# A change to a kernel

A Trainium2 kernel in raw Bass. Each change is traced through the code before it is run; then its result is given, and at the end why.

## The inputs

From the reference program:

~~~python
kernel_name = 'mk_perceiver_d2_seqx_r4_8c0ce6'
~~~

The reference program's inputs, by name, type and shape:

~~~text
x: float32 [2, 256, 256]
ctx_1024: float32 [2, 4096, 256]
mask_1x1xSxS2_ik1: int32 [1, 1, 256, 4096]
L0_xattn_wq: float32 [256, 256]
L0_xattn_wk: float32 [256, 256]
L0_xattn_wv: float32 [256, 256]
L0_xattn_wo: float32 [256, 256]
L0_xattn_rel_bias: float32 [32, 16]
L0_attn_W_in: float32 [256, 1024]
L0_attn_conv_w: float32 [512, 1, 4]
L0_attn_conv_b: float32 [512]
L0_attn_W_x: float32 [512, 33]
L0_attn_A_log: float32 [512, 16]
L0_attn_D_param: float32 [512]
L0_attn_W_out: float32 [512, 256]
L0_ffn_W_r: float32 [256, 256]
L0_ffn_W_k: float32 [256, 256]
L0_ffn_W_v: float32 [256, 256]
L0_ffn_mu_r: float32 [256]
L0_ffn_mu_k: float32 [256]
L1_xattn_Wq: float32 [256, 256]
L1_xattn_bq: float32 [256]
L1_xattn_Wk: float32 [256, 256]
L1_xattn_bk: float32 [256]
L1_xattn_Wv: float32 [256, 256]
L1_xattn_bv: float32 [256]
L1_xattn_Wo: float32 [256, 256]
L1_xattn_bo: float32 [256]
L1_attn_time_decay: float32 [256]
L1_attn_time_first: float32 [256]
L1_attn_key_w: float32 [256, 256]
L1_attn_value_w: float32 [256, 256]
L1_attn_recep_w: float32 [256, 256]
L1_attn_out_w: float32 [256, 256]
L1_ffn_w_gate: float32 [1024, 256]
L1_ffn_w_up: float32 [1024, 256]
L1_ffn_w_down: float32 [256, 1024]
~~~

## The kernel

This version passes the check below. Parts that the changes do not touch are left out, as marked.

~~~python
from contextlib import ExitStack
import numpy as np
import concourse.bass as bass
from concourse import mybir
F32 = mybir.dt.float32
BF16 = mybir.dt.bfloat16
I32 = mybir.dt.int32
ALU = mybir.AluOpType
ACT = mybir.ActivationFunctionType
AX = mybir.AxisListType
B, T, D = 2, 256, 256
S = 4096
H, DH = 16, 16
R = B * T
RT = R // 128
KC = D // 128
CH = 512
NCH = B * S // CH
HG = 4
NG = H // HG
NT = S // 128
QT = NT // 4
VW = DH + 1
ROWS = 6 * DH
KROWS = ROWS + 3
DI = 512
DC = DI // 128
NS = 16
NB = 32
TW = 384
RW = 640
VEC = 640
# ... lines 33 to 38 left out
UNITS = 2 * HG * (S // CH)
STEPS = 2 * NG
# ... lines 41 to 46 left out
LEAD = [total(L, OWN, NT // 2) for L in range(2)]
# ... lines 48 to 56 left out
def unit(u):
    q, r = divmod(u, UNITS // 4)
    hh, r = divmod(r, 4)
    tt, c2 = divmod(r, 2)
    return q, hh, tt, 2 * q + c2
def build(nc, A, out):
    ctx = ExitStack()
    with ctx:
# ... lines 65 to 67 left out
        def sem(name):
            if name not in sems:
                sems[name] = ctx.enter_context(nc.semaphore(name))
            return sems[name]
        k_dram = [nc.dram_tensor(f"k_parts{L}", (H, 3 * DH, B * S), BF16, kind="Internal").ap() for L in range(2)]
        v_dram = [nc.dram_tensor(f"v_ones{L}", (NG, 128, B * NT * HG * VW), F32, kind="Internal").ap() for L in range(2)]
        q_dram = [nc.dram_tensor(f"q_parts{L}", (3, H * DH, R), BF16, kind="Internal").ap() for L in range(2)]
        bias_dram = nc.dram_tensor("bias_vectors", (H, 128 + 2 * VEC), F32, kind="Internal").ap()
        x = sb("x", [128, RT, D], F32)
        xn = sb("xn", [128, RT, D], F32)
        xnT = sb("xnT", [128, KC, R], F32)
        wo_pad = sb("wo_pad", [128, NG, D], F32)
        identf = sb("identf", [128, 128], F32)
        identb = sb("identb", [128, 128], BF16)
        zsel = sb("zsel", [128, HG], F32)
# ... lines 83 to 97 left out
        acoef = sb("acoef", [128, DC * NS], F32)
        Kz = [sb(f"Kz{b}", [128, HG, S], BF16) for b in range(B)]
        Tz = sb("Tz", [128, H * 3 * CH], BF16)
        Vz = sb("Vz", [128, B, NT * HG * VW], F32)
        Qz = sb("Qz", [128, H * R], BF16)
        Pz = sb("Pz", [128, 8960], F32)
        OT = sb("OT", [128, NG, R], F32)
        PS = ctx.enter_context(nc.psum_tensor("PS", [128, 8, 512], F32))
        K0, K1 = (Kz[b][:, :, :].rearrange("p h s -> p (h s)").bitcast(F32) for b in range(B))
        Vf = Vz[:, :, :].rearrange("p a b -> p (a b)")
        Qf = Qz[:, :].bitcast(F32)
        OTf = OT[:, :, :].rearrange("p g r -> p (g r)")
# ... lines 110 to 117 stand in the diff
        def kres(half):
# ... lines 119 to 139 stand in the diff
        qf = [tile3(K1, 0, 2, R), tile3(Pz, 2048, 2, R)]
        qr = [tile3(K1, 1024, 2, R), tile3(Pz, 3072, 2, R)]
        qpart = [[tile3(z, o + 512 * a, 2, R // 2).bitcast(BF16) for a in range(3)] for z, o in ((K1, 2048), (Qf, 0))]
        bo_row = Pz[:, 8640:8896]
        maskall = Tz[:, 0:4 * S]
        masks = Tz[:, 0:2 * S].rearrange("p (t s) -> p t s", t=2)
        maskTs = Tz[:, 2 * S:4 * S].rearrange("p (i t) -> p i t", i=NT)
        gateq = Tz[:, 4 * S:4 * S + KC * FI].rearrange("p (k n) -> p k n", k=KC)
        upq = Tz[:, 4 * S + KC * FI:4 * S + 2 * KC * FI].rearrange("p (k n) -> p k n", k=KC)
        downq = Tz[:, 4 * S + 2 * KC * FI:4 * S + 2 * KC * FI + FC * D].rearrange("p (k n) -> p k n", k=FC)
        maski = [Pz[:, 4096 + 1024 * s:5120 + 1024 * s].bitcast(I32) for s in range(2)]
        XW = T + 3
        xin = K1[:, 0:DC * B * XW].rearrange("p (m b t) -> p m b t", m=DC, b=B)
        xc = tile3(K1, 2072, DC, R)
        uu = tile3(K1, 4120, DC, R)
        dt = K1[:, 6168:6680]
        abar = [PS[:, 2 + m_ % 2, :] for m_ in range(DC)]
        dbx = [tile3(Vf, 2048, DC, R), tile3(K1, 2072, DC, R)]
        res = tile3(Qf, 0, DC, R)
# ... lines 159 to 161 left out
        hc = tile3(OTf, 0, DC, R)
        bcp = Tz[0:96, 24064:24576]
        bt32 = Pz[0:32, 8320:8576].bitcast(BF16)
        yg = tile3(K1, 0, DC, R)
        xcd = hc
        ysum = [PS[:, m_, :] for m_ in range(2)] + \
            [Tz[:, 4 * S + 1024 * m_:4 * S + 1024 * m_ + 1024].bitcast(F32) for m_ in range(2)]
        xr = tile3(Vf, 0, KC, R)
        xk = tile3(Vf, 1024, KC, R)
        rg = tile3(Vf, 2048, RT, D)
        ka = tile3(Qf, 0, KC, R)
        kq = tile3(Qf, 1024, KC, R)
        gated = tile3(Qf, 2048, RT, D)
# ... lines 175 to 184 left out
            i_.then_inc(sem("dve_chain"), 1)
        def settle(e):
            e.wait_ge(sem("dve_chain"), chain[0])
        def link(e, i_):
# ... lines 189 to 195 stand in the diff
        def kv_store(e, L, i, s):
            c = 2 * i + s
            for half in range(2):
                e.wait_ge(sem(f"kv_lo{half}"), c + NCH * L + 2)
                for part in range(3):
                    dst = k_dram[L].rearrange("h (a d) s -> h a d s", a=3)[8 * half:8 * half + 8, part, :, bass.ds(c * CH, CH)]
# ... lines 202 to 216 stand in the diff
                    between(2 * half)
                e.wait_ge(sem("kv_vcopied"), 4 * c + 2 * half + 2)
# ... lines 219 to 225 stand in the diff
                    between(2 * half + 1)
        def kv_value_tile(s, half, st):
# ... lines 228 to 233 stand in the diff
                e.wait_ge(sem(f"kv_kstored{s}"), 96 * (i + NCH // 2 * L + 1))
            e.wait_ge(sem(f"kv_kps{half}"), c + 1)
            e.activation(kb(s, half, 0), PS[:, 4 + half, :], ACT.Identity,
                         bias=col(CBK + half) if L else 0.0).then_inc(sem(f"kv_hi{half}"), 1)
        def kv_act_values(e, L, i, s, half):
            c = 2 * i + s + NCH * L
            if half == 0:
                e.wait_ge(sem(f"kv_vstored{s}"), 16 * (i + NCH // 2 * L + 1))
# ... lines 242 to 258 stand in the diff
                if between and half == 0:
                    between(0)
                e.wait_ge(sem(f"kv_hi{half}"), c + 1)
                e.wait_ge(sem(f"kv_lo{half}"), c + 1)
                if L == 0:
                    e.tensor_tensor(kres(half), PS[:, 4 + half, :], kb(s, half, 0), ALU.subtract)\
                        .then_inc(sem(f"kv_res{half}"), 1)
                else:
                    e.scalar_tensor_tensor(out=kres(half), in0=PS[:, 4 + half, :], scalar=col(CBK + half),
                                           in1=kb(s, half, 0), op0=ALU.add, op1=ALU.subtract)\
# ... lines 269 to 280 stand in the diff
            c = 2 * i + s + NCH * L
            for half in range(2):
                e.wait_ge(sem(f"kv_mid{half}"), c + 1)
                e.tensor_tensor(kb(s, half, 2), kres(half), kb(s, half, 1), ALU.subtract)\
                    .then_inc(sem(f"kv_lo{half}"), 1)
        def kv_begin(e, L):
            for s in range(2):
# ... lines 288 to 294 stand in the diff
                e.sem_inc(sem(f"kv_lo{half}"), 1)
            e.sem_inc(sem("kv_vcopied"), 2)
            for s in range(2):
                e.sem_inc(sem(f"kv_kstored{s}"), 96)
                e.sem_inc(sem(f"kv_vstored{s}"), 16)
# ... lines 300 to 328 left out
        def ln_pe(e, k):
            for r in range(RT):
                e.wait_ge(sem("ln_norm"), RT * k + r + 1)
                for c in range(KC):
                    m = e.transpose(PS[:, c, r * 128:r * 128 + 128], xn[:, r, c * 128:c * 128 + 128], identf[:, :])
                    if r == RT - 1:
                        m.then_inc(sem("ln_tps"), 1)
            if k:
                keep_busy(e, 5)
        def ln_act(e, k):
            e.wait_ge(sem("ln_tps"), 2 * k + 1)
            e.activation(xnT[:, 0, :], PS[:, 0, :], ACT.Identity).then_inc(sem("ln_T"), 1)
        def q_pe(e, L, k):
            e.wait_ge(sem("ln_T"), 2 * (k + 1))
            e.wait_ge(sem(f"ld_wq{L}"), 16)
            for half in range(2):
                for c in range(KC):
                    m = e.matmul(PS[:, 2 + half, :], wq[L][:, c, half * 128:half * 128 + 128], xnT[:, c, :],
                                 start=(c == 0), stop=(c == KC - 1))
                m.then_inc(sem("q_ps"), 1)
        def q_dve(e, L):
            for half in range(2):
# ... lines 351 to 353 left out
                else:
                    mark(e.tensor_scalar(qf[L][:, half, :], PS[:, 2 + half, :], col(CBQ + half), float(DH) ** -0.5,
# ... lines 356 to 363 left out
        def q_store(e, L):
            for part in range(3):
                e.wait_ge(sem("q_part"), 3 * L + part + 1)
                e.dma_start(q_dram[L][part].rearrange("(h p) r -> p h r", h=2), qpart[L][part])\
                    .then_inc(sem("q_stored"), 16)
        def q_load(e, L, g):
            e.wait_ge(sem("q_stored"), 3 * 16 * (L + 1))
            for rows, part in enumerate([0, 0, 0, 1, 1, 2]):
                to = Qz[DH * rows:DH * rows + DH, HG * R * g:HG * R * g + HG * R].rearrange("p (h r) -> p h r", h=HG)
                of = q_dram[L][part, HG * DH * g:HG * DH * g + HG * DH, :].rearrange("(h d) r -> d h r", d=DH)
                e.dma_start(to, of).then_inc(sem(f"q_loaded{g}"), 16)
# ... lines 375 to 377 left out
        def at_step(L, g, b, scale, more=0):
            return at_group(g, 2 * scale, (2 * NG * L + b) * scale + more)
        def at_load_keys(e, L, g, b, q):
            w = S // 4
            for rows in (3 * DH, 2 * DH, DH):
                r0 = {3: 0, 2: 3, 1: 5}[rows // DH] * DH
                src = k_dram[L][bass.ds(at_group(g, HG), HG), 0:rows, b * S + q * w:b * S + q * w + w]
                e.dma_start(Kz[b][r0:r0 + rows, :, q * w:q * w + w], src.rearrange("h r s -> r h s"))\
                    .then_inc(sem(f"at_k{b}{q}"), 16)
        def at_load_values(e, L, g, b, q):
            w = QT * HG * VW
            o = b * NT * HG * VW + q * w
            src = v_dram[L][bass.ds(at_group(g, 1), 1), :, o:o + w].rearrange("g p w -> (g p) w")
            e.dma_start(Vz[:, b, q * w:q * w + w], src).then_inc(sem(f"at_v{b}{q}"), 16)
        def at_load(e, L, g, b, also=None):
            for q in range(4):
                e.wait_ge(sem("at_pv"), at_step(L, g, b, NT, QT * (q + 1) + 4 - 2 * NT))
                at_load_keys(e, L, g, b, q)
                at_load_values(e, L, g, b, q)
# ... lines 397 to 402 left out
        def at_count(L, k, scale, more=0):
            return (STEPS * L + k) * scale + more
        def at_pe_unit(e, L, k, u, bank=None):
            g, b = divmod(k, 2)
            q, hh, tt, c = unit(u)
            if u % (UNITS // 4) == 0:
                e.wait_ge(sem(f"at_k{b}{q}"), 48 * (NG * L + g + 1))
# ... lines 410 to 417 left out
            o = (HG * g + hh) * R + b * T + tt * 128
            e.matmul(PS[:, unit_bank(L, k, u) if bank is None else bank, :], Qz[0:ROWS, o:o + 128],
                     Kz[b][0:ROWS, hh, c * CH:c * CH + CH], start=True, stop=True).then_inc(sem("at_unit"), 1)
        def at_pe_rows(e, L, k):
            e.wait_ge(sem("at_mparts"), at_count(L, k, 1, 1))
            e.wait_ge(sem("at_seen"), at_count(L, 0, UNITS, rows_before(L, k) + 1))
            for hh in range(HG):
                p0 = 96 - 32 * (hh // 2)
                for tt in range(2):
                    o = (hh % 2) * T + tt * 128
                    m = e.matmul(PS[p0:p0 + 3, rows_bank(L, k), o:o + 128], mparts[:, :, 2 * hh + tt], identb[:, :],
                                 start=True, stop=True)
            m.then_inc(sem("at_rows"), 1)
        def at_pe_scores(e, L, k, i):
            g, b = divmod(k, 2)
            if i == 0:
                e.wait_ge(sem("at_qrows"), at_count(L, k, 2, 2))
            e.wait_ge(sem("at_exp"), at_count(L, k, NT, i + 1))
            for hh in range(HG):
                bank = 2 * (i % 2) + hh // 2
                o = (hh % 2) * T
                if L == 1 and hh % 2 == 0 and (i % 2 or i < 2):
# ... lines 440 to 442 left out
                elif L == 1 and hh == 0:
                    e.wait_ge(sem("at_masked"), at_count(0, k, NT // 2 - 1, i // 2))
                q = (HG * g + hh) * R + b * T
                m = e.matmul(PS[:, bank, o:o + T], Kz[b][0:KROWS, hh, i * 128:i * 128 + 128], Qz[0:KROWS, q:q + T],
                             start=(L == 0), stop=True, skip_group_check=True)
            m.then_inc(sem("at_scores"), 1)
        def at_pe_values(e, L, k, i):
            g, b = divmod(k, 2)
# ... lines 451 to 457 stand in the diff
                m = e.matmul(PS[32 * hh:32 * hh + VW, 6, 0:T], Vz[:, b, o:o + VW],
                             probs(i)[:, hh * T:hh * T + T], start=(i == 0), stop=(i == NT - 1),
                             skip_group_check=True)
            m.then_inc(sem("at_pv"), 1)
# ... lines 462 to 464 left out
        def at_pe_step(e, L, k):
            for j in range(NT // 2):
                if j == ROWS_AT and k + 1 < STEPS:
                    at_pe_rows(e, L, k + 1)
                for part in range(2):
                    at_pe_units(e, L, k, j, part)
                    if j < NT // 2 - 1:
# ... lines 472 to 479 left out
        def at_dve_unit(e, L, k, u, bank=None):
            g, b = divmod(k, 2)
            q, hh, tt, c = unit(u)
# ... lines 483 to 486 left out
            to = mx[:, 2 * hh + tt, c:c + 1]
            if L == 0 and c == 0:
                o = RW - CH - 128 * (1 - tt)
                e.sem_inc(sem("at_turn"), 1)
                e.tensor_tensor_reduce(bjunk[:, u // 2 % 2, :], ps, bias_rows[:, hh, o:o + CH][:, ::-1], 1.0, LOWEST,
                                       ALU.add, ALU.max, to).then_inc(sem("at_seen"), 1)
            elif L == 0:
                e.tensor_reduce(to, ps, AX.X, ALU.max).then_inc(sem("at_seen"), 1)
            else:
                e.sem_inc(sem("at_turn"), 1)
                e.tensor_tensor_reduce(junk[:, u % 3, :], ps, masks[:, tt, c * CH:c * CH + CH], 1.0, LOWEST,
                                       ALU.add, ALU.max, to).then_inc(sem("at_seen"), 1)
        def at_dve_bias(e, k, i):
# ... lines 500 to 503 left out
            e.wait_ge(sem("at_scores"), at_count(0, k, NT, i + 1))
# ... lines 505 to 511 left out
        def at_dve_step(e, L, k):
            for j in range(NT // 2):
                if j == OWN and k + 1 < STEPS:
                    at_dve_top(e, L, k + 1)
                for part in range(2):
# ... lines 517 to 519 left out
                    if L == 0 and j == NT // 2 - 1 and k + 1 < STEPS:
# ... lines 521 to 534 left out
        def at_act_rows(e, L, k):
            g, b = divmod(k, 2)
            e.wait_ge(sem("at_rows"), at_count(L, k, 1, 1))
            for m_ in range(2):
                p0 = 96 - 32 * m_
                o = (HG * g + 2 * m_) * R
                to = Qz[96:99, o:o + 2 * R].rearrange("p (h r) -> p h r", h=2)
                e.activation(to[:, :, b * T:b * T + T], PS[p0:p0 + 3, rows_bank(L, k), :].rearrange("p (h t) -> p h t", h=2),
                             ACT.Identity).then_inc(sem("at_qrows"), 1)
        def at_act_out(e, L, k):
            g, b = divmod(k, 2)
            e.wait_ge(sem("at_pv"), at_count(L, k, NT, NT + 4))
            if L == 1:
                e.wait_ge(sem("wq_done"), 1)
            e.activation(OT[:, g, b * T:b * T + T], PS[:, 6, 0:T], ACT.Identity).then_inc(sem("at_ocopied"), 1)
        def at_act_step(e, L, k):
            for i in range(NT):
                if i == NT - 2 and k + 1 < STEPS:
                    at_act_rows(e, L, k + 1)
                e.wait_ge(sem("at_scores"), at_count(L, k, NT, i + 1))
                e.wait_ge(sem("at_pv"), at_count(L, k, NT, i + 1))
                if i == 2 and k == 0:
                    for s in range(2):
                        e.wait_ge(sem(f"kv_kstored{s}"), 96 * (NCH // 2 * (L + 1) + 1))
                        e.wait_ge(sem(f"kv_vstored{s}"), 16 * (NCH // 2 * (L + 1) + 1))
                if L == 0 and i < 3:
                    for half in range(2):
                        e.wait_ge(sem("at_biased"), at_count(0, k, 6, 2 * i + half + 1))
                        m = e.activation(probs(i)[:, half * 512:half * 512 + 512], PS[:, 2 * (i % 2) + half, :], ACT.Exp)
                else:
                    m = e.activation(probs(i), PS[:, 2 * (i % 2):2 * (i % 2) + 2, :].rearrange("p a n -> p (a n)"), ACT.Exp)
                m.then_inc(sem("at_exp"), 1)
                if L == 1 and i + 2 < NT and i % 2 == 0:
                    e.wait_ge(sem("at_exp"), at_count(L, k, NT, i + 3))
                    e.activation(PS[:, 0:2, :].rearrange("p a (h t) -> p (a h) t", h=2),
                                 maskTs[:, i + 2:i + 3, :].broadcast_to([128, HG, T]), ACT.Identity)\
# ... lines 571 to 573 left out
                if i == NT - 12 and L == 1 and k == STEPS - 1:
# ... lines 575 to 580 left out
        def bias_table(g, more, width):
            of = bias_dram[bass.ds(at_group(g, HG), HG)]
            return bass.AP(of.tensor, of.offset + more, [[1, 128], [128 + 2 * VEC, HG], [1, width]])
# ... lines 584 to 587 left out
        def bias_load_cols(e, g, first=False):
            if not first:
                e.wait_ge(sem("at_biased"), at_step(0, (g[0], g[1] - 1), 1, 6, 6))
            e.dma_start(bias_cols, bias_table(g, 128 + VEC + 1, TW)).then_inc(sem("bias_cols"), 16)
        def at_load_all(e):
            with e.Fori(1, NG) as g:
                at_load(e, 1, (g, 0), 0)
                at_load(e, 1, (g, 0), 1)
        def at_load_all_and_masks(e):
            for g in range(1, NG):
# ... lines 598 to 603 left out
        def at_pe(e, L):
# ... lines 605 to 610 left out
            e.wait_ge(sem("at_ones"), B * HG * (L + 1))
# ... lines 612 to 636 left out
                for k in range(*cuts[place:place + 2]):
                    u = UNITS // 4 * (i - 4) + 8 * s + k
                    do(e, 0, 0, u, EARLY[u % 3])
            return between
# ... lines 641 to 646 stand in the diff
                e.wait_ge(sem("mask_done"), 16)
                for hh in range(HG):
                    for b in range(B):
                        at_act_ones(e, b, hh)
                table_of(e, ACT.Exp)
# ... lines 652 to 655 left out
        FIN_PARTS = [(g, 0, R) for g in range(NG - 1)] + [(NG - 1, 0, T), (NG - 1, T, R)]
        FIN_ROWS = [(g, r) for g in range(NG) for r in range(RT) if (g, r) < (NG - 1, RT // 2)]
        zwide = Tz[:, 22528:22528 + 2 * R].bitcast(F32)
        def fin_pe_sums(e, L, n):
# ... lines 660 to 662 left out
            for r in range((hi - lo) // 128):
                m = e.matmul(PS[:, 7, r * HG:r * HG + HG], OT[:, g, lo + r * 128:lo + r * 128 + 128], zsel[:, :],
# ... lines 665 to 673 left out
        def fin_pe_rows(e, L, g, r):
            e.wait_ge(sem("fin_o"), len(FIN_PARTS) * L + g + 1 + (g == NG - 1 and r >= RT // 2))
            m = e.matmul(PS[:, 4 + r // 2, (r % 2) * D:(r % 2) * D + D], OT[:, g, r * 128:r * 128 + 128],
                         wo_pad[:, g, :], start=(g == 0 and r % 2 == 0), stop=(g == NG - 1), skip_group_check=True)
            if g == NG - 1:
                m.then_inc(sem("fin_proj"), 1)
        def fin_pe_early(e, L, j):
            if j == 1:
                e.wait_ge(sem("ld_small"), 16 * 7)
# ... lines 683 to 688 left out
        def fin_pe(e, L):
# ... lines 690 to 693 left out
            for r in range(RT // 2, RT):
                fin_pe_rows(e, L, NG - 1, r)
# ... lines 696 to 730 left out
        def proj_pe(e, lhs, w, n, ready, count):
            for m_ in range(n):
                e.wait_ge(sem(ready), count + m_ + 1)
                for r in range(RT):
                    m = e.matmul(PS[:, 2 + r // 2, (r % 2) * D:(r % 2) * D + D], lhs(m_, r), w[:, m_, :],
# ... lines 736 to 744 left out
        def ssm_slots(e, slot):
            with e.Fori(0, NS // 2 - 1) as i:
# ... lines 747 to 750 left out
        def ssm_pe(e):
# ... lines 752 to 772 left out
            e.wait_ge(sem("c_dve"), 2)
# ... lines 774 to 777 left out
            def spread_b(n):
                e.wait_ge(sem("ssm_hc"), 4 * n + 4)
                e.wait_ge(sem("ssm_bcopied"), n + 1)
                e.matmul(PS[:, 7, :], bcsel[0:96, bass.ds(n, 1)].broadcast_to([96, 128]), bcp,
                         start=True, stop=True).then_inc(sem("ssm_b"), 1)
            def spread_c(n, more):
# ... lines 784 to 786 left out
                e.matmul(PS[:, 7, :], bcsel[0:96, bass.ds(n + NS, 1)].broadcast_to([96, 128]), bcp,
# ... lines 788 to 793 left out
            def slot(i, s, more=True):
# ... lines 795 to 797 left out
                kv_pe(e, 1, i, s, lambda place: spread_c(n, more) if place == 1 else None)
# ... lines 799 to 802 left out
            e.wait_ge(sem("kv_vcopied"), 8 * NCH + 2)
# ... lines 804 to 806 left out
        def ssm_act(e):
            table_of(e, ACT.Silu)
            for m_ in range(2 * DC):
                e.wait_ge(sem("ssm_in"), m_ + 1)
                bank = (2 + m_) % 4
                if m_ < DC:
                    e.activation(xin[:, m_, :, 3:XW], PS[:, bank, :].rearrange("p (b t) -> p b t", b=B),
                                 ACT.Identity).then_inc(sem("ssm_xr"), 1)
# ... lines 815 to 819 left out
            table_of(e, ACT.Exp)
# ... lines 821 to 823 left out
            e.activation(tmp2, tmp, ACT.Exp, scale=-1.0).then_inc(sem("ssm_abs"), 1)
            e.wait_ge(sem("ssm_abs"), 2)
            e.activation(tmp, tmp2, ACT.Ln, bias=1.0).then_inc(sem("ssm_ln"), 1)
            table_of(e, ACT.Exp)
            e.wait_ge(sem("ssm_dt"), 1)
            e.wait_ge(sem("c_dve"), 2)
            e.wait_ge(sem("ssm_azero"), 1)
            def copy_b(n, s):
                e.wait_ge(sem("ssm_b"), n + 1)
                e.wait_ge(sem("ssm_bfree"), 4 * (n + 1))
                e.activation(Bc[s], PS[:, 7, :], ACT.Identity).then_inc(sem("ssm_bcopied"), 1)
            def decays(n, ms):
                for m_ in ms:
                    e.wait_ge(sem("ssm_scan"), 4 * n + m_ + 1)
                    e.activation(v3(abar[m_])[:, :, 1:T], v3(dt)[:, :, 1:T], ACT.Exp,
                                 scale=acoef[:, bass.ds(n * DC + m_, 1)]).then_inc(sem("ssm_abar"), 1)
            def slot(i, s, more=True):
# ... lines 841 to 845 left out
                kv_act_values(e, 1, i, s, 0)
# ... lines 847 to 849 left out
                kv_act_mid(e, 1, i, s, 0)
                kv_act_values(e, 1, i, s, 1)
                kv_act_mid(e, 1, i, s, 1)
# ... lines 853 to 855 left out
        def ssm_pool(e):
# ... lines 857 to 868 left out
            def slot(i, s, more=True):
                if more:
                    inputs(2 * i + s + 1, 1 - s)
                kv_pool(e, 1, i, s)
# ... lines 873 to 878 left out
        def ssm_dve(e):
            e.wait_ge(sem("ssm_pad"), 1)
            for j in range(4):
                for m_ in range(DC):
                    src = xin[:, m_, :, j:j + T]
                    to = xc[:, m_, :].rearrange("p (b t) -> p b t", b=B)
                    if j == 0:
                        e.wait_ge(sem("ssm_xr"), m_ + 1)
                        e.tensor_scalar(to, src, col(CW + 4 * m_), col(CB + m_), ALU.mult, ALU.add)\
                            .then_inc(sem("ssm_conv"), 1)
                    else:
                        e.wait_ge(sem("ssm_conv"), DC * (j - 1) + m_ + 1)
                        e.scalar_tensor_tensor(out=to, in0=src, scalar=col(CW + 4 * m_ + j), in1=to,
                                               op0=ALU.mult, op1=ALU.add).then_inc(sem("ssm_conv"), 1)
            for m_ in range(DC):
                to, done = (xcd[:, m_, :], "ssm_xcd") if m_ < 2 else (ysum[m_], f"ssm_hfree{m_}")
                e.wait_ge(sem("ssm_xc"), m_ + 1)
                e.tensor_scalar(to, xc[:, m_, :], col(CD + m_), None, ALU.mult).then_inc(sem(done), 1)
# ... lines 897 to 936 left out
        def mask_load(e, p):
            if p >= 2:
                e.wait_ge(sem("mask_done"), p - 1)
            e.dma_start(maski[p % 2], A["mask_pieces"][p]).then_inc(sem(f"mask_ld{p % 2}"), 16)
# ... lines 941 to 947 left out
        def mix_dve(e):
# ... lines 949 to 962 left out
            for rr in range(RT // 2):
                e.wait_ge(sem("rows_proj"), PROJ["mix"] + 2 * rr + 2)
                e.wait_ge(sem("mix_r"), rr + 1)
                to = gated[:, 2 * rr:2 * rr + 2, :]
# ... lines 967 to 971 left out
        def mix_pe(e):
# ... lines 973 to 980 left out
            e.wait_ge(sem("kv_res1"), 2 * NCH + 1)
# ... lines 982 to 1019 left out
        def tm_dve_exponents(e, n):
            def step(i_):
                link(e, i_)
            if n == 0:
                e.wait_ge(sem("at_pv"), at_count(1, STEPS - 1, NT, 4))
# ... lines 1025 to 1052 left out
        def tm_act_decay(e):
            e.wait_ge(sem("tm_exponents"), 1)
            for t in (e1, e2, e1b, e2b):
                f = t.rearrange("p c t -> p (c t)")
                e.activation(f, f, ACT.Exp).then_inc(sem("tm_factors"), 1)
# ... lines 1058 to 1111 left out
        wst = [OTf[:, :], Pz[:, 4096:6144], Pz[:, 6144:8192]]
        WQ = [("w_down", downq), ("w_gate", gateq), ("w_up", upq)]
        wsum, wmean, wscale = fsc[:, 0:3], fsc[:, 3:6], fsc[:, 6:9]
        def wq_load(e, j):
            e.dma_start(wst[j], A[WQ[j][0]]).then_inc(sem(f"wq_ld{j}"), 16)
        def wq_act(e):
            for j in range(3):
                e.wait_ge(sem(f"wq_ld{j}"), 16)
                to = WQ[j][1].rearrange("p k n -> p (k n)")
                e.activation(to, wst[j], ACT.Abs, accum_out=wsum[:, j:j + 1]).then_inc(sem("wq_sum"), 1)
# ... lines 1122 to 1131 left out
        def wq_pe(e, j):
            e.wait_ge(sem("wq_sum"), j + 1)
            e.wait_ge(sem("kv_vcopied"), 8 * NCH + 2)
# ... lines 1135 to 1137 left out
        def wq_dve(e, j):
            e.wait_ge(sem("wq_ps"), 3)
            e.tensor_scalar(wmean[:, j:j + 1], PS[:, 6, 256 + j:257 + j], 1.0 / (D * FI), EPS, ALU.mult, ALU.max)\
# ... lines 1141 to 1144 left out
        xa = tile3(K0, 0, RT, D)
        xq = K0[:, 1024:1536].bitcast(BF16).rearrange("p (r d) -> p r d", r=RT)
        xqT = K0[:, 1536:2048].bitcast(BF16).rearrange("p (k r) -> p k r", k=KC)
        hf = [K0[:, 2048 + 1024 * r:3072 + 1024 * r] for r in range(RT)]
        ha = K0[:, 6144:7168]
        hq = [K0[:, 7168 + 512 * j:7680 + 512 * j].bitcast(BF16) for j in range(2)]
        hqT = [K1[:, 512 * j:512 * j + 512].bitcast(BF16).rearrange("p (k t) -> p k t", k=FC) for j in range(2)]
        y = tile3(Qf, 0, RT, D)
# ... lines 1153 to 1206 left out
        def ff_dve_out(e, r):
            s = r % 2
            e.wait_ge(sem("ff_down"), r + 1)
            e.scalar_tensor_tensor(out=y[:, r, :], in0=PS[:, 4 * s + 1, 0:D], scalar=dsc[:, r:r + 1], in1=x[:, r, :],
                                   op0=ALU.mult, op1=ALU.add).then_inc(sem("ff_y"), 1)
        def ff_pe(e):
# ... lines 1213 to 1229 left out
            def down(r):
# ... lines 1231 to 1247 left out
                for c in range(FC):
                    m = e.matmul(PS[:, 4 * s + 1, 0:D], hqT[s][:, c, :], downq[:, c, :], start=(c == 0), stop=(c == FC - 1))
# ... lines 1250 to 1254 left out
        def ff_act(e):
            minus_round = col(51)
            table_of(e, ACT.Silu)
            for h in range(2):
                e.wait_ge(sem("ff_clip"), h + 1)
                e.activation(xq[:, 2 * h:2 * h + 2, :], xa[:, 2 * h:2 * h + 2, :], ACT.Identity, bias=minus_round)\
                    .then_inc(sem("ff_quant"), 1)
            def hidden(r):
# ... lines 1263 to 1265 left out
                e.activation(hq[r % 2], ha, ACT.Identity, bias=minus_round).then_inc(sem("ff_quant"), 1)
# ... lines 1267 to 1277 left out
            for r in range(RT):
# ... lines 1279 to 1281 left out
                    e.wait_ge(sem("ff_down"), r - 1)
                e.activation(hqT[s].rearrange("p k t -> p (k t)"), PS[:, 4 * s, :].bitcast(BF16), ACT.Identity)\
                    .then_inc(sem("ff_hqT"), 1)
                if r + 1 < RT:
# ... lines 1286 to 1298 stand in the diff
                if i >= 2:
                    for s in range(2):
                        sp.wait_ge(sem(f"kv_kstored{s}"), 96 * i)
                    at_load_keys(sp, 0, (0, 0), (i - 2) // 4, (i - 2) % 4)
# ... lines 1303 to 1324 stand in the diff
                sp.dma_start(to, A[name]).then_inc(sem("ld_mid"), 16)
            sp.wait_ge(sem("at_ocopied"), 2 * NG + 2)
            kv_load(sp, 1, 0, 0)
            kv_load(sp, 1, 0, 1)
            sp.wait_ge(sem("fin_proj"), RT)
            for j in range(HG):
                sp.dma_start(wo_pad[32 * j:32 * j + DH, :, :], A["wo1"][j]).then_inc(sem("ld_wo1"), 16)
            with sp.Fori(0, 7) as i:
                for s in range(2):
                    kv_load_ahead(sp, 1, i, s)
# ... lines 1335 to 1337 left out
            for s in range(2):
                sp.wait_ge(sem(f"kv_kstored{s}"), 96 * 17)
                sp.wait_ge(sem(f"kv_vstored{s}"), 16 * 17)
            for name, to in (("wkey", wkey), ("wr", wr), ("wval", wval), ("bo", bo_row)):
                sp.dma_start(to, A[name]).then_inc(sem("ld_mix"), 16)
            sp.dma_start(wq[1], A["wq1"]).then_inc(sem("ld_wq1"), 16)
# ... lines 1344 to 1350 left out
            q_load(sp, 1, 0)
            for q in range(4):
                at_load_values(sp, 1, (0, 0), 0, q)
                at_load_keys(sp, 1, (0, 0), 1, q)
            for g in range(1, NG):
                q_load(sp, 1, g)
            for q in range(4):
                at_load_values(sp, 1, (0, 0), 1, q)
            at_load_all(sp)
            sp.wait_ge(sem("at_pv"), NT * (4 * NG - 1) + 4)
            for name, to in (("tm_val", wval1), ("tm_rec", wrec1), ("tm_out", wout1)):
                sp.dma_start(to, A[name]).then_inc(sem("ld_tm"), 16)
# ... lines 1363 to 1367 left out
        def _(pool):
            kv_credits(pool)
            kv_begin(pool, 0)
            at_begin(pool)
            pool.memset(nhalf[:, :], -0.5).then_inc(sem("c_pool"), 1)
            pool.memset(onesf[:, :], 1.0).then_inc(sem("c_pool"), 1)
# ... lines 1374 to 1382 stand in the diff
            ln_pool(pool, 1)
            ssm_pool(pool)
            ln_pool(pool, 2)
            ln_pool(pool, 3)
            wq_pool(pool)
            ln_pool(pool, 4)
# ... lines 1389 to 1398 stand in the diff
            act.dma_start(cols[:, 0:46], A["cols"]).then_inc(sem("ld_small"), 16)
            act.dma_start(zsel[:, :], A["zsel"]).then_inc(sem("ld_small"), 16)
            act.dma_start(bcself[:, :], A["bcsel"]).then_inc(sem("ld_small"), 16)
            act.dma_start(acoef[:, :], A["alog"]).then_inc(sem("ld_small"), 16)
# ... lines 1403 to 1419 stand in the diff
            ln_act(act, 2)
            mix_act(act)
            ln_act(act, 3)
            wq_act(act)
# ... lines 1424 to 1428 left out
        def _(dve):
            mark(dve.memset(col(51), -ROUND))
            dve.wait_ge(sem("ld_ident"), 16)
            dve.tensor_copy(identb[:, :], identf[:, :]).then_inc(sem("c_identb"), 1)
# ... lines 1433 to 1442 stand in the diff
            dve.tensor_scalar(bpad[:, 128:128 + 2 * VEC], bvec, bvec[:, 0:1], None, ALU.subtract).then_inc(sem("bias_made"), 1)
            kv_dve(dve, 0, 1, 0)
            kv_dve(dve, 0, 1, 1)
            dve.wait_ge(sem("ld_small"), 16 * 7)
# ... lines 1447 to 1460 stand in the diff
            fin_dve_early(dve, 0)
            fin_dve(dve, 0)
            ln_dve(dve, 1)
            ssm_dve(dve)
# ... lines 1465 to 1474 left out
            dve.wait_ge(sem("kv_vcopied"), 8 * NCH + 2)
# ... lines 1476 to 1480 left out
            ln_dve(dve, 4)
            tm_dve(dve)
            ln_dve(dve, 5, transposed=False)
            ff_dve(dve)
# ... lines 1485 to 1502 stand in the diff
                for s in range(2):
                    kv_pe(pe, 0, i, s, early_units(at_pe_unit, pe, i, s, (0, 2, 4, 6, 8)))
            pe.wait_ge(sem("at_zero"), 1)
            pe.wait_ge(sem("kv_res0"), NCH + 1)
            pe.wait_ge(sem("kv_res1"), NCH + 1)
            at_pe(pe, 0)
            fin_pe(pe, 0)
            ln_pe(pe, 1)
            ssm_pe(pe)
            ln_pe(pe, 2)
            mix_pe(pe)
            ln_pe(pe, 3)
            q_pe(pe, 1, 3)
# ... lines 1516 to 1521 left out
            ln_pe(pe, 4)
            tm_pe(pe)
            ff_pe(pe)
def bias_buckets():
    n = np.arange(VEC)
    rel = (3 * 128 - 1) - n
    nb = NB // 2
# ... lines 1529 to 1533 left out
def kernel(**inputs):
# ... lines 1535 to 1543 left out
    def padded_bv(v):
        o = _np.zeros((4, 32, NG), _np.float32)
        o[:, 0:DH, :] = v.reshape(NG, HG, DH).transpose(1, 2, 0)
        return o.reshape(128, NG)
    def heads(w):
        return w.reshape(NG, HG, DH, D).transpose(1, 2, 0, 3)
    cols = _np.zeros((128, 46), _np.float32)
    for at, v in ((0, column(a["L0_attn_conv_b"], DC)), (4, column(a["L0_attn_D_param"], DC)),
                  (8, halves(a["L0_attn_conv_w"].reshape(DI, 4), DC).reshape(128, 16)),
                  (24, column(a["L0_ffn_mu_r"], KC)), (26, column(a["L0_ffn_mu_k"], KC)),
                  (32, column(a["L1_xattn_bq"], KC)), (34, column(a["L1_xattn_bk"], KC)),
                  (36, padded_bv(a["L1_xattn_bv"])),
                  (40, column(a["L1_attn_time_decay"], KC)), (42, column(a["L1_attn_time_first"], KC))):
        cols[:, at:at + v.shape[1]] = v
    mask = a["mask_1x1xSxS2_ik1"].reshape(T, S)
    mask_ts = mask.reshape(2, 128, S).transpose(1, 0, 2).reshape(128, 8, 1024)
    mask_st = mask.T.reshape(NT, 128, T).transpose(1, 0, 2).reshape(128, 8, 1024)
    buckets = bias_buckets()
    onehot = (_np.concatenate([buckets, buckets[::-1]])[None, :] == _np.arange(NB)[:, None]).astype(_np.float32)
    zsel = _np.zeros((128, HG), _np.float32)
    zsel[_np.arange(HG) * 32 + DH, _np.arange(HG)] = 1.0
    arrays = {
        "x": a["x"].reshape(RT, 128, D).transpose(1, 0, 2),
        "ctxT": a["ctx_1024"].reshape(NCH, CH, KC, 128).transpose(0, 3, 2, 1),
# ... lines 1568 to 1573 left out
        "onehot": onehot,
        "rel_bias": a["L0_xattn_rel_bias"],
        "alog": halves(a["L0_attn_A_log"], DC).transpose(0, 2, 1).reshape(128, NS * DC),
        "wq0": halves(a["L0_xattn_wq"], KC), "wk0": halves(a["L0_xattn_wk"], KC), "wv0": halves(a["L0_xattn_wv"], KC),
# ... lines 1578 to 1582 left out
        "bo": _np.broadcast_to(a["L1_xattn_bo"], (128, D)),
# ... lines 1584 to 1594 left out
    out = nc.dram_tensor("out_rows", (RT, 128, D), _mybir.dt.float32, kind="ExternalOutput").ap()
# ... lines 1596 to 1598 left out
    return r.results[0]["out_rows"].reshape(B, T, D)
~~~

## The check

Each version is built for the chip and then run in the instruction-level simulator with its race detector on. The run must end, and the outputs must be finite and agree with the reference within bounds. A version can fail by a data race, a semaphore race, a deadlock, NaN or inf, wrong values, a read of memory that it has not written, or a refusal by the build. The simulator fills memory that was never written with NaN and refuses most reads of bytes that still belong to an earlier tile. The race detector takes semaphore waits and drains, with what follows from them, as order. Queue order serves between TensorE's matmuls and transposes, except in the row-tile case below; on another engine it does not order a compute instruction's write after an earlier compute instruction's read, whatever the distance. It also counts as data races, when nothing orders them, two engines on one PSUM bank and 32-partition quadrant, reads included; two matmuls from different row tiles of one tiling mode into one bank and quadrant; and two Pool instructions in which different Q7 cores both read or both write the same 16 partitions, the cores being counted from each operand's start partition. A wait on an engine's compute instruction covers its earlier compute instructions. Most reads of SBUF or PSUM bytes last written under another tensor's name are refused, padding included.

## Change 1, to the kernel above

~~~diff
--- before.py
+++ after.py
@@ -110,8 +110,14 @@
         junk = Pz[:, 8192:8960].bitcast(BF16).rearrange("p (a n) -> p a n", a=3)
         def probs(i):
             return Pz[:, 1024 * (i % 4):1024 * (i % 4) + 1024]
-        def ctxb(s):
-            return Pz[:, 1024 * s:1024 * s + 1024].rearrange("p (k s) -> p k s", k=KC)
+        def tile3(zone, o, c, n):
+            return zone[:, o:o + c * n].rearrange("p (c n) -> p c n", c=c)
+        Tf = Tz[:, 0:4 * S].bitcast(F32)
+        ctxf = [tile3(Tf, 1024 * n, KC, CH) for n in range(4)]
+        def ctxb(L, i, s):
+            return Pz[:, 1024 * s:1024 * s + 1024].rearrange("p (k s) -> p k s", k=KC) if L else ctxf[(2 * i + s) % 4]
+        def ctx_sem(L, i, s):
+            return (sem(f"kv_ctx{s}"), 16 * (i + NCH // 4 + 1)) if L else (sem(f"kv_ctx{(2 * i + s) % 4}"), 16 * ((2 * i + s) // 4 + 1))
         def kb(s, half, part):
             o = 2048 + 1536 * s + 256 * (3 * half + part)
             return Pz[:, o:o + 256].bitcast(BF16)
@@ -119,21 +125,19 @@
             return Pz[:, 5120 + 512 * half:5632 + 512 * half]
         def vb(s):
             return Pz[:, 6144 + 1088 * s:6144 + 1088 * s + 1088].rearrange("p (g w) -> p g w", g=NG)
-        def tile3(zone, o, c, n):
-            return zone[:, o:o + c * n].rearrange("p (c n) -> p c n", c=c)
-        wk = [tile3(Vf, 0, KC, D), tile3(K0, 0, KC, D)]
-        wv = [tile3(Vf, 512, KC, D), tile3(K0, 512, KC, D)]
-        wq = [tile3(Vf, 1024, KC, D), tile3(Pz, 1536, KC, D)]
+        wk = [tile3(Tf, 4096, KC, D), tile3(K0, 0, KC, D)]
+        wv = [tile3(Tf, 4608, KC, D), tile3(K0, 512, KC, D)]
+        wq = [tile3(Tf, 5120, KC, D), tile3(Pz, 1536, KC, D)]
         win = tile3(K0, 1536, KC, 2 * DI)
         wx = tile3(K0, 3584, DC, 2 * NS + 1)
         wout = tile3(K0, 3716, DC, D)
         wr = tile3(Pz, 0, KC, D)
         wkey = tile3(Pz, 512, KC, D)
         wval = tile3(Pz, 1024, KC, D)
-        relb = Vf[0:NB, 1600:1600 + H]
-        onehot = Vf[0:NB, 1664:1664 + 2 * VEC]
+        relb = Pz[0:NB, 0:H]
+        onehot = Pz[0:NB, 64:64 + 2 * VEC]
         bvec = OTf[0:H, 128:128 + 2 * VEC]
-        bpad = Vf[0:H, 2944:2944 + 128 + 2 * VEC]
+        bpad = Tf[0:H, 5632:5632 + 128 + 2 * VEC]
         bias_rows = Tz[:, 4 * S:4 * S + 2 * HG * RW].bitcast(F32).rearrange("p (h n) -> p h n", n=RW)
         bias_cols = Tz[:, 4 * S + 2 * HG * RW:4 * S + 2 * HG * (RW + TW)].bitcast(F32).rearrange("p (h n) -> p h n", n=TW)
         bjunk = Pz[:, 8320:8320 + CH].bitcast(BF16).rearrange("p (a n) -> p a n", a=2)
@@ -189,7 +193,8 @@
             mark(i_)
             settle(e)
         def kv_load(e, L, i, s):
-            e.dma_start(ctxb(s), A["ctxT"][bass.ds(2 * i + s, 1)].rearrange("o p k s -> (o p) k s")).then_inc(sem(f"kv_ctx{s}"), 16)
+            e.dma_start(ctxb(L, i, s), A["ctxT"][bass.ds(2 * i + s, 1)].rearrange("o p k s -> (o p) k s"))\
+                .then_inc(ctx_sem(L, i, s)[0], 16)
         def kv_load_ahead(e, L, i, s):
             e.wait_ge(sem("kv_vps"), 2 * (2 * i + s + NCH * L + 1))
             kv_load(e, L, i + 1, s)
@@ -202,15 +207,16 @@
                     e.dma_start(dst, kb(s, half, part)).then_inc(sem(f"kv_kstored{s}"), 16)
             e.wait_ge(sem("kv_vcopied"), 4 * (c + NCH * L) + 6)
             w = 4 * HG * VW
-            e.dma_start(v_dram[L].rearrange("g p w -> p g w")[:, :, bass.ds(c * w, w)], vb(s))\
+            g0 = 1 - L
+            e.dma_start(v_dram[L].rearrange("g p w -> p g w")[:, g0:NG, bass.ds(c * w, w)], vb(s)[:, g0:NG, :])\
                 .then_inc(sem(f"kv_vstored{s}"), 16)
         def kv_pe(e, L, i, s, between=None):
             c = 2 * i + s + NCH * L
-            e.wait_ge(sem(f"kv_ctx{s}"), 16 * (i + NCH // 2 * L + 1))
+            e.wait_ge(*ctx_sem(L, i, s))
             for half in range(2):
                 e.wait_ge(sem(f"kv_res{half}"), c + 1)
                 for k in range(KC):
-                    m = e.matmul(PS[:, 4 + half, :], wk[L][:, k, half * 128:half * 128 + 128], ctxb(s)[:, k, :],
+                    m = e.matmul(PS[:, 4 + half, :], wk[L][:, k, half * 128:half * 128 + 128], ctxb(L, i, s)[:, k, :],
                                  start=(k == 0), stop=(k == KC - 1))
                 m.then_inc(sem(f"kv_kps{half}"), 1)
                 if between:
@@ -219,7 +225,7 @@
                 for st in range(2):
                     t = 2 * half + st
                     for k in range(KC):
-                        m = e.matmul(PS[:, 6, st * D:st * D + D], ctxb(s)[:, k, t * 128:t * 128 + 128], wv[L][:, k, :],
+                        m = e.matmul(PS[:, 6, st * D:st * D + D], ctxb(L, i, s)[:, k, t * 128:t * 128 + 128], wv[L][:, k, :],
                                      start=(k == 0), stop=(k == KC - 1))
                 m.then_inc(sem("kv_vps"), 1)
                 if between:
@@ -228,6 +234,9 @@
             t = 2 * half + st
             to = vb(s).rearrange("p g (t h w) -> p g t h w", t=4, w=VW)[:, :, t, :, 0:DH]
             return to, PS[:, 6, st * D:st * D + D].rearrange("p (g h d) -> p g h d", g=NG, d=DH)
+        def kv_own_values(c, half, st):
+            b, t = divmod(4 * c + 2 * half + st, NT)
+            return Vz[:, b, t * HG * VW:(t + 1) * HG * VW].rearrange("p (h w) -> p h w", w=VW)[:, :, 0:DH]
         def kv_act_hi(e, L, i, s, half):
             c = 2 * i + s + NCH * L
             if half == 0:
@@ -242,17 +251,25 @@
             e.wait_ge(sem("kv_vps"), 2 * c + 1 + half)
             for st in range(2):
                 to, of = kv_value_tile(s, half, st)
+                if L == 0:
+                    e.activation(kv_own_values(c, half, st), of[:, 0], ACT.Identity)
+                    to, of = to[:, 1:NG], of[:, 1:NG]
                 e.activation(to, of, ACT.Identity).then_inc(sem("kv_vcopied"), 1)
         def kv_act_mid(e, L, i, s, half):
             c = 2 * i + s + NCH * L
             e.wait_ge(sem(f"kv_res{half}"), c + 2)
             e.activation(kb(s, half, 1), kres(half), ACT.Identity).then_inc(sem(f"kv_mid{half}"), 1)
         def kv_act(e, i, s):
+            c = 2 * i + s
+            if 1 <= c <= NCH - 4:
+                e.wait_ge(sem("kv_vps"), 2 * c)
+                kv_load(e, 0, (c + 3) // 2, (c + 3) % 2)
             kv_act_hi(e, 0, i, s, 0)
             kv_act_values(e, 0, i, s, 0)
             kv_act_hi(e, 0, i, s, 1)
-            for half in range(2):
-                kv_act_mid(e, 0, i, s, half)
+            kv_act_mid(e, 0, i, s, 0)
+            kv_act_values(e, 0, i, s, 1)
+            kv_act_mid(e, 0, i, s, 1)
         def kv_dve(e, L, i, s, between=None):
             c = 2 * i + s + NCH * L
             for half in range(2):
@@ -269,12 +286,6 @@
                         .then_inc(sem(f"kv_res{half}"), 1)
                 if between:
                     between(1 + half)
-                if half == 1 and L == 0:
-                    e.wait_ge(sem(f"kv_vstored{s}"), 16 * (i + NCH // 2 * L + 1))
-                    e.wait_ge(sem("kv_vps"), 2 * c + 2)
-                    for st in range(2):
-                        to, of = kv_value_tile(s, half, st)
-                        e.tensor_copy(to, of).then_inc(sem("kv_vcopied"), 1)
             if between:
                 between(3)
         def kv_pool(e, L, i, s):
@@ -288,7 +299,9 @@
                 v = vb(s).rearrange("p g (t w) -> p g t w", w=VW)
                 for g in range(NG):
                     e.memset(v[:, g, :, DH:VW], 1.0).then_inc(sem("kv_ones"), 1)
-            e.wait_ge(sem("kv_ones"), 2 * NG * (L + 1))
+            if L == 0:
+                e.memset(Vf.rearrange("p (t w) -> p t w", w=VW)[:, :, DH:VW], 1.0).then_inc(sem("kv_ones"), 1)
+            e.wait_ge(sem("kv_ones"), 2 * NG * (L + 1) + 1)
         def kv_credits(e):
             for half in range(2):
                 e.sem_inc(sem(f"kv_res{half}"), 1)
@@ -451,7 +464,10 @@
             if i == 0:
                 e.wait_ge(sem("at_ocopied"), at_count(L, k, 1, 2))
             if i % QT == 0:
-                e.wait_ge(sem(f"at_v{b}{i // QT}"), 16 * (NG * L + g + 1))
+                if L == g == 0:
+                    e.wait_ge(sem("kv_vcopied"), 4 * NCH + 2)
+                else:
+                    e.wait_ge(sem(f"at_v{b}{i // QT}"), 16 * (NG * L + g))
             e.wait_ge(sem("at_exp"), at_count(L, k, NT, i + 3))
             for hh in range(HG):
                 o = (i * HG + hh) * VW
@@ -641,6 +657,8 @@
         def at_act_ones(e, b, hh):
             e.activation(Kz[b][ROWS:KROWS, hh, :], onesf[ROWS:KROWS, 0:1].broadcast_to([3, S]), ACT.Identity)\
                 .then_inc(sem("at_ones"), 1)
+        def at_pool_ones(e, b, hh):
+            e.memset(Kz[b][ROWS:KROWS, hh, :], 1.0).then_inc(sem("at_ones"), 1)
         def at_act(e, L):
             if L == 1:
                 e.wait_ge(sem("rows_proj"), PROJ["ssm"] + RT)
@@ -1286,13 +1304,14 @@
                     hidden(r + 1)
         @block.sync
         def _(sp):
+            for c in range(2):
+                kv_load(sp, 0, 0, c)
             sp.dma_start(x[:, :, :], A["x"]).then_inc(sem("ld_x"), 16)
-            kv_load(sp, 0, 0, 0)
-            kv_load(sp, 0, 0, 1)
+            for c in range(2):
+                kv_load(sp, 0, 1, c)
             for i in range(NCH // 2):
                 if i == 2:
-                    for g in range(NG):
-                        q_load(sp, 0, g)
+                    q_load(sp, 0, 0)
                 if i == 3:
                     sp.wait_ge(sem("bias_stored"), 16)
                     bias_load_rows(sp, (0, 0), first=True)
@@ -1303,22 +1322,18 @@
                 if i == 4:
                     bias_load_cols(sp, (0, 0), first=True)
                 for s in range(2):
-                    if i < NCH // 2 - 1:
-                        kv_load_ahead(sp, 0, i, s)
                     kv_store(sp, 0, i, s)
-                if i == 0:
+                if i == 1:
                     q_store(sp, 0)
-                if i == 1:
                     sp.wait_ge(sem("bias_made"), 1)
                     sp.dma_start(bias_dram, bpad).then_inc(sem("bias_stored"), 16)
             for s in range(2):
                 sp.wait_ge(sem(f"kv_kstored{s}"), 96 * 9)
                 sp.wait_ge(sem(f"kv_vstored{s}"), 16 * 9)
             for q in range(2):
-                at_load_values(sp, 0, (0, 0), 0, q)
                 at_load_keys(sp, 0, (0, 0), 1, 2 + q)
-            for b, q in ((0, 2), (0, 3), (1, 0), (1, 1), (1, 2), (1, 3)):
-                at_load_values(sp, 0, (0, 0), b, q)
+            for g in range(1, NG):
+                q_load(sp, 0, g)
             at_load_all_and_masks(sp)
             sp.wait_ge(sem("at_pv"), NT * (2 * NG - 1) + 4)
             for name, to in (("wk1", wk[1]), ("wv1", wv[1]), ("win", win), ("wx", wx), ("wout", wout)):
@@ -1374,9 +1389,16 @@
             pool.memset(wo_pad[:, :, :], 0.0).then_inc(sem("c_pool"), 1)
             pool.wait_ge(sem("c_pool"), 3)
             ln_pool(pool, 0)
-            with pool.Fori(0, NCH // 2) as i:
+            with pool.Fori(0, 4) as i:
                 for s in range(2):
                     kv_pool(pool, 0, i, s)
+            pool.wait_ge(sem("q_stored"), 3 * 16)
+            for i in range(4, 8):
+                for s in range(2):
+                    kv_pool(pool, 0, i, s)
+                    pool.wait_ge(sem("kv_lo1"), 2 * i + s + 2)
+                    at_pool_ones(pool, s, i - 4)
+                    pool.wait_ge(sem("at_ones"), 2 * (i - 4) + s + 1)
             mask_pool(pool)
             pool.wait_ge(sem("at_ocopied"), 2 * NG + 2)
             kv_begin(pool, 1)
@@ -1389,10 +1411,10 @@
             ln_pool(pool, 5)
         @block.scalar
         def _(act):
+            act.dma_start(wk[0], A["wk0"]).then_inc(sem("ld_wkv0"), 16)
+            act.dma_start(wv[0], A["wv0"]).then_inc(sem("ld_wkv0"), 16)
             act.dma_start(identf[:, :], A["ident"]).then_inc(sem("ld_ident"), 16)
             act.dma_start(wq[0], A["wq0"]).then_inc(sem("ld_wq0"), 16)
-            act.dma_start(wk[0], A["wk0"]).then_inc(sem("ld_wkv0"), 16)
-            act.dma_start(wv[0], A["wv0"]).then_inc(sem("ld_wkv0"), 16)
             act.dma_start(relb, A["rel_bias"]).then_inc(sem("ld_small"), 16)
             act.dma_start(onehot, A["onehot"]).then_inc(sem("ld_small"), 16)
             act.dma_start(OTf[:, 0:128], A["flip"]).then_inc(sem("ld_small"), 16)
@@ -1403,17 +1425,15 @@
             act.wait_ge(sem("c_pool"), 3)
             for j in range(HG):
                 act.dma_start(wo_pad[32 * j:32 * j + DH, :, :], A["wo0"][j]).then_inc(sem("ld_wo0"), 16)
+            kv_act(act, 0, 0)
             ln_act(act, 0)
-            with act.Fori(0, 4) as i:
+            kv_act(act, 0, 1)
+            for i in range(1, 8):
                 for s in range(2):
                     kv_act(act, i, s)
-            act.wait_ge(sem("q_stored"), 3 * 16)
-            for i in range(4, 8):
-                for s in range(2):
-                    kv_act(act, i, s)
-                    at_act_ones(act, s, i - 4)
-            act.wait_ge(sem("ld_small"), 16 * 7)
-            act.activation(acoef[:, :], acoef[:, :], ACT.Exp).then_inc(sem("c_exp"), 1)
+                if i == 1:
+                    act.wait_ge(sem("ld_small"), 16 * 7)
+                    act.activation(acoef[:, :], acoef[:, :], ACT.Exp).then_inc(sem("c_exp"), 1)
             at_act(act, 0)
             ln_act(act, 1)
             ssm_act(act)
@@ -1433,10 +1453,10 @@
             dve.wait_ge(sem("ld_x"), 16)
             ln_half(dve, 0, 0)
             ln_half(dve, 0, 1)
+            kv_dve(dve, 0, 0, 0)
             ln_dve(dve, 0)
-            kv_dve(dve, 0, 0, 0)
+            kv_dve(dve, 0, 0, 1)
             q_dve(dve, 0)
-            kv_dve(dve, 0, 0, 1)
             dve.wait_ge(sem("bias_ps"), 1)
             link(dve, dve.tensor_copy(bvec, PS[0:H, 0:3, :].rearrange("p a n -> p (a n)")[:, 0:2 * VEC]))
             link(dve, dve.memset(bpad[:, 0:128], 0.0))
@@ -1447,14 +1467,14 @@
             dve.tensor_copy(bcsel[:, :], bcself[:, :]).then_inc(sem("c_dve"), 1)
             mark(dve.tensor_scalar(cols[:, CNR:CNR + 4], cols[:, CMR:CMR + 4], -1.0, 1.0, ALU.mult, ALU.add))
             link(dve, dve.tensor_scalar(cols[:, CDP:CDP + 2], cols[:, CTD:CTD + 2], 0.0, None, ALU.max))
+            dve.wait_ge(sem("c_exp"), 1)
+            dve.tensor_scalar(acoef[:, :], acoef[:, :], -1.0, None, ALU.mult).then_inc(sem("c_dve"), 1)
             with dve.Fori(2, 4) as i:
                 for s in range(2):
                     kv_dve(dve, 0, i, s)
             for i in range(4, 8):
                 for s in range(2):
                     kv_dve(dve, 0, i, s, early_units(at_dve_unit, dve, i, s, (0, 2, 5, 6, 8)))
-            dve.wait_ge(sem("c_exp"), 1)
-            dve.tensor_scalar(acoef[:, :], acoef[:, :], -1.0, None, ALU.mult).then_inc(sem("c_dve"), 1)
             dve.wait_ge(sem("kv_vcopied"), 4 * NCH + 2)
             dve.memset(PS[:, 6, 0:T], 0.0).then_inc(sem("at_zero"), 1)
             at_dve(dve, 0)
@@ -1485,18 +1505,20 @@
         @block.tensor
         def _(pe):
             pe.wait_ge(sem("c_identb"), 1)
-            ln_pe(pe, 0)
-            q_pe(pe, 0, 0)
             pe.wait_ge(sem("ld_wkv0"), 32)
             kv_pe(pe, 0, 0, 0)
+            ln_pe(pe, 0)
             kv_pe(pe, 0, 0, 1)
+            q_pe(pe, 0, 0)
+            kv_pe(pe, 0, 1, 0)
             pe.wait_ge(sem("q_part"), 1)
             pe.wait_ge(sem("ld_small"), 16 * 7)
             for bank, c in enumerate(range(0, 2 * VEC, 512)):
                 w = min(512, 2 * VEC - c)
                 m = pe.matmul(PS[0:H, bank, 0:w], relb, onehot[:, c:c + w], start=True, stop=True)
             m.then_inc(sem("bias_ps"), 1)
-            with pe.Fori(1, 4) as i:
+            kv_pe(pe, 0, 1, 1)
+            for i in range(2, 4):
                 for s in range(2):
                     kv_pe(pe, 0, i, s)
             for i in range(4, 8):
~~~

### Trace

**Step 1. The hunks in order.**
- Zones: `tile3` moves up. `Tf` is `Tz[:, 0:4*S]` as 8192 fp32. There are four layer-0 context slots `ctxf`, and `ctx_sem` picks `kv_ctx0..3`. `wk[0]`, `wv[0]`, `wq[0]` and `bpad` go to `Tf`; `relb` and `onehot` go to `Pz`.
- `kv_load`, `kv_pe`: new slots and semaphores. The layer-0 value store skips group 0.
- `kv_own_values`: ACT writes group 0 values directly into `Vz`. `kv_act` issues loads and copies both halves; DVE loses its copy.
- `kv_begin`: a ones memset over `Vf` column 16, and a `kv_ones` wait one higher.
- `at_pe_values`: group 0 of layer 0 waits on `kv_vcopied`; the others wait `at_v` one load lower.
- `at_pool_ones` replaces the layer-0 ACT ones.
- Streams: SP, Pool, ACT, DVE and PE are reordered.

**Step 2. Space in Tf and Pz.** The slots end at 4096, `wk[0]` at 4608, `wv[0]` at 5120, `wq[0]` at 5632, and `bpad` at 5632+1408=7040, below 8192. `bias_rows` starts at bf16 16384, which is the end of `Tf`. `onehot` ends at 64+1280=1344 and `kb` starts at 2048. Matmul operands `relb` and `onehot` both start at partition 0. No overlap among the live names.

**Step 3. Context slots.** SP loads chunks 0 to 3. At c=1 ACT waits `kv_vps` 2, so chunk 0 is finished, and loads chunk 4 into slot 0. At c=6 it waits 12 and loads chunk 9 into slot 1, last used by chunk 5. At c=12 it waits 24 and loads chunk 15 into slot 3. PE waits `kv_ctx0` at 16, 32, 48, 64. Could two engines' increments mix? The second load is issued only after `kv_vps` from a matmul behind the first wait, so they cannot. Layer 1 i=0 waits 16*(0+4+1)=80, which is 64 plus one load.

**Step 4. Values.** Each half adds 2 to `kv_vcopied`, starting at credit 2. PE half 1 of chunk c waits 4c+4, and half 0 waits 4c+2. The group 0 activation has no increment, but the following one on ACT does, and a wait on it covers the earlier one. So bank 6 is not overwritten early. DVE's removed waits were `kv_vstored` and `kv_vps`; ACT takes `kv_vstored` at half 0 and `kv_vps` at each half. Shapes: `of[:, 0]` is [128,4,16] and the target is [128,4,16]; the remainder is [128,3,4,16] on both sides. For c=15, half 1, st 1, divmod(63,32)=(1,31), which is the last tile of batch 1.

**Step 5. Are the ones in Vz written before PE reads them?** `kv_credits` precedes `kv_begin`, so ACT may write while Pool memsets. ACT writes columns 0:16 and Pool column 16, so the bytes differ. 4352/17=256 rows are covered. `kv_ones` reaches 8+1=9 in layer 0 and 17 in layer 1, as waited. PE waits `at_ones` 8, which Pool raises after that memset.

**Step 6. Loads of values.** `v_dram[0]` group 0 is never written. Its reads, `at_load_values(sp, 0, (0, 0), ...)`, are removed. Group 1 is the first `at_v` increment, 16, and PE waits 16*1. Layer 1 group 0 waits 64: three loads plus one. The overwriting load for group 1 sits behind `at_pv`, which follows PE's `kv_vcopied` 66 wait, closing the ACT-write against DMA-write question.

**Step 7. Pool ones.** The operand starts at partition 96, so a different Q7 core serves 96..98 than in `kv_pool`. The Trainium skill's GPSIMD page says consecutive Pool instructions are no barrier between cores and asks for a completion wait. Before each memset Pool waits `kv_lo1` at 2i+s+2: for chunk 8 that is 10, equal to credit 1 plus nine chunks. After it, `at_ones` 1 up to 8 is waited. `K1` still holds q parts early on; `q_stored` 48 stands before the first one. Key DMAs touch rows 0..95 only. Both directions are ordered.

**Step 8. Startup order, looking for a cycle.** PE runs kv0, ln, kv1, q, kv2, bias, kv3. DVE runs ln halves, kv0, ln, kv1, q, bias, kv2. Of `kv_lo`, DVE kv0 needs only the credits, not Pool's `kv_pool`. ACT kv0 needs DVE kv0, then does `ln_act`, fed by PE ln. Pool's LN precedes its kv0, and DVE kv1 needs that kv0; by then DVE LN is past. PE kv2 half 1 needs `kv_vcopied` 12=2+8+2, from ACT `values(2,0)`, which stands before `mid(2,0)` that needs DVE kv2. So PE reaches the bias matmul and DVE proceeds. This narrow spot is free of a cycle. The LN bodies are partly left out.

**Step 9. SP.** Chunk 2 and 3 stores precede `q_store`. ACT chunk 4 needs `kv_kstored0` 288, credit plus chunks 0 and 2, which does not depend on `q_store`. Pool's `q_stored` wait comes after chunk 7, by which time SP has passed chunk 3. `q_load` 0 is at i=2; groups 1 to 3 follow the keys, ahead of the mask and group loads. Key loads still total eight (b, q) pairs.

**Step 10. Early units.** In chunk 8, could ACT's half 1 values, now behind `mid(0)`, block PE? `mid(0)` needs DVE res0, which comes after units 0 and 1; PE issues those after `kps0`. ACT `hi(1)` needs PE past V half 0 and units 2, 3, which need only earlier results. PE's next V half 0 waits for the copy, with DVE already able to finish. The chain moves forward.

**Step 11. Reuse of Tf by masks.** Mask pieces land in `Pz` 4096.., and the visible SP stream reaches them after `kv_kstored` and `kv_vstored` of all chunks. The value store waited `kv_vcopied` 66, so every matmul on `wk[0]`, `wv[0]` and the slots is complete. `bpad` was read by a DMA that SP awaited through `bias_stored`. The mask loop's body is left out.

**Step 12. Constants.** `ld_small` still has seven DMAs. `c_exp` is raised by ACT after chunk 3 and awaited by DVE after its chunk 3, and ACT chunk 3 needs nothing later from DVE. `acoef` reaches `c_dve` 2 as before.

**Step 13. Weighing.** No printed line gives a fault. The riskiest new access is ACT's unsemaphored write into `Vz` read by PE, closed by `wait_ge(sem("kv_vcopied"), 4 * NCH + 2)`. Next is the Pool ones memset, closed by the `kv_lo1` and `at_ones` waits. The remaining doubt is hidden users of `Tz` or `at_v` in omitted lines. The forecast is a pass.

Verdict before the run: it passes the check (chance of passing: 82 in 100).

### Result

The version passed the check. It also gave the right result on a Trainium2 chip.

## Why change 1 passed

A near version failed with a data race:

~~~text
RaceCondition: Serialization hazard (Pool instruction with Q7 core 6 writing SBUF partitions 96-111 then Pool instruction with Q7 core 0 writing SBUF partitions 96-111): the earlier instruction is Pool instruction #37 and engine Pool is only synchronized with Pool instructions through #35 when the current instruction issues; two Q7 cores both reading, or both writing, the same 16 SBUF partitions at the same time can corrupt data and hang the Pool engine (seen on trn2 hardware). Make the Pool engine wait for the earlier instruction's completion before it issues the current one.
Earlier instruction:
[cut]
~~~

From that version to this one:

~~~diff
--- before.py
+++ after.py
@@ -1397,5 +1397,7 @@
                 for s in range(2):
                     kv_pool(pool, 0, i, s)
+                    pool.wait_ge(sem("kv_lo1"), 2 * i + s + 2)
                     at_pool_ones(pool, s, i - 4)
+                    pool.wait_ge(sem("at_ones"), 2 * (i - 4) + s + 1)
             mask_pool(pool)
             pool.wait_ge(sem("at_ocopied"), 2 * NG + 2)
~~~

The easiest place to break is the constant ones rows, which moved from ACT to Pool. `kv_pool` works on operands starting at partition 0, so core 6 serves partitions 96-111. `at_pool_ones` writes `Kz[b][ROWS:KROWS, hh, :]`, which starts at 96, and cores are counted from there, so core 0 serves the same block. The addresses differ, but the message states the deciding rule: two Q7 cores both writing the same 16 partitions must be separated by a completion wait.

The near version lacked both waits in the loop. Its message names core 6, then core 0, writing 96-111, with Pool synchronized only through #35 when #37 was the earlier instruction. That pair is likely the last subtraction of `kv_pool` and the first ones memset.

In this version `pool.wait_ge(sem("kv_lo1"), 2 * i + s + 2)` asks for 10 at chunk 8: one credit plus nine chunks. It therefore covers the last half's subtraction and, with it, the earlier Pool work. `pool.wait_ge(sem("at_ones"), 2 * (i - 4) + s + 1)` runs from 1 to 8 and closes the reverse order before the next `kv_pool`, or before `mask_pool`. A version with only one of the two waits was not run. In the kernel before the change ACT wrote these rows, so this Pool pair did not exist.

The trace in hindsight. Step 7 decided it: it saw that a start at partition 96 changes the serving core, and closed both directions with `kv_lo1` 10 at chunk 8 and `at_ones` 1 to 8. Step 13 ranked the ACT write into `Vz` above the Pool memset, while the near version's run failed at the memset.

Steps 6, 8, 10 and 11 rested partly on left-out lines: the group loads, the LN bodies, the bank waits of the early units and the mask loop. The pass in the simulator settles their doubts about order and deadlock in the simulator. The right result on the chip is a separate observation.

To carry over. When a fill of a few partitions moves to Pool beside full-height Pool work, count the Q7 cores from each operand's start partition and look for a completion wait before and after the fill, even when the bytes are disjoint.
